# Extra clock-keeping matmuls on the TensorE across the gating, routing, expert and result-summing phases

A Trainium2 kernel in raw Bass, reviewed for correctness before it was run.

## The reference

~~~python
import numpy as np
import jax
import jax.numpy as jnp
def _softmax(x, axis=-1):
    return jax.nn.softmax(x, axis=axis)
def _gelu(x):
    return jax.nn.gelu(x, approximate=True)
def _silu(x):
    return jax.nn.silu(x)
def _sigmoid(x):
    return jax.nn.sigmoid(x)
def _layernorm(x, axis=-1, eps=1e-05):
    m = jnp.mean(x, axis=axis, keepdims=True)
    v = jnp.var(x, axis=axis, keepdims=True)
    return (x - m) / jnp.sqrt(v + eps)
def _scatter_add(tgt, idx, src, axis=0):
    return tgt.at[idx].add(src)
def _segment_sum(src, seg, n):
    return jax.ops.segment_sum(src, seg, n)
kernel_name = 'mk_decoder_postln_d1_seqx_r8_d3d1ed'
def setup_inputs(seed: int=0):
    np.random.seed(seed)
    _w = jnp.asarray
    def _rec_inputs():
        import jax
        import jax.numpy as jnp
        _rk = jax.random.key(seed)
        x = 7.22e-05 + 1 * jax.random.normal(jax.random.fold_in(_rk, 1), (64, 64, 256), jnp.float32)
        _lenS = 64 - jax.random.randint(jax.random.fold_in(_rk, 7), (64,), 0, max(1, 64 // 4) + 1, jnp.int32)
        _lenS2 = 64 - jax.random.randint(jax.random.fold_in(_rk, 8), (64,), 0, max(1, 64 // 4) + 1, jnp.int32)
        _ctx_2048P = jax.random.normal(jax.random.fold_in(_rk, 11), (64, 16, 256), jnp.float32)
        _ctx_2048c = jax.random.dirichlet(jax.random.fold_in(_rk, 511), 0.3 * jnp.ones((16,), jnp.float32), (64, 64))
        _ctx_2048t = jnp.einsum('bsk,bkd->bsd', _ctx_2048c, _ctx_2048P)
        _ctx_2048t = _ctx_2048t * jax.lax.rsqrt(jnp.mean(jnp.square(_ctx_2048t)) + 1e-12) * 0.953939
        ctx_2048 = 4.13588e-05 + 0.999923 * (_ctx_2048t + 0.3 * jax.random.normal(jax.random.fold_in(_rk, 611), (64, 64, 256), jnp.float32))
        return (x, ctx_2048)
    x, ctx_2048 = _rec_inputs()
    def _L0_attn_setup():
        import jax, jax.numpy as jnp
        import numpy as np
        B, S, D, H = (2, 256, 256, 16)
        HD = D // H
        NEG = jnp.float32(-1000000000.0)
        key = jax.random.key(seed)
        ks = jax.random.split(key, 6)
        slopes = np.array([2 ** (-8.0 * (i + 1) / H) for i in range(H)], dtype=np.float32)
        return {'hidden_states': jax.random.normal(ks[0], (B, S, D), jnp.float32), 'qkv_w': jax.random.normal(ks[1], (3 * D, D), jnp.float32) * (1.0 / np.sqrt(D)), 'qkv_b': jax.random.normal(ks[2], (3 * D,), jnp.float32) * 0.01, 'out_w': jax.random.normal(ks[3], (D, D), jnp.float32) * (1.0 / np.sqrt(D)), 'out_b': jax.random.normal(ks[4], (D,), jnp.float32) * 0.01, 'alibi_slopes': jnp.asarray(slopes)}
    _L0_attn_all = _L0_attn_setup()
    _L0_attn_in = {k: v for k, v in _L0_attn_all.items() if k in ('qkv_w', 'qkv_b', 'out_w', 'out_b', 'alibi_slopes')}
    del _L0_attn_all
    def _L0_xattn_setup():
        import jax, jax.numpy as jnp
        import numpy as np
        B, S, DIM, HD = (4, 128, 256, 128)
        H = DIM // HD
        GN_EPS = 0.001
        def _decay_masks(n_heads, seq_len):
            gam = 1.0 - 2.0 ** (-5.0 - jnp.arange(n_heads, dtype=jnp.float32))
            idx = jnp.arange(seq_len, dtype=jnp.float32)
            expo = idx[None, :] - idx[:, None]
            D = jnp.where(expo[None, :, :] <= 0, gam[:, None, None] ** expo[None, :, :], 0.0)
            return D / jnp.sqrt(D.sum(axis=-1))[:, None, :]
        key = jax.random.key(seed)
        ks = jax.random.split(key, 8)
        x = jax.random.normal(ks[0], (B, S, DIM), dtype=jnp.float32)
        k = jax.random.normal(ks[1], (B, S, DIM), dtype=jnp.float32)
        v = jax.random.normal(ks[2], (B, S, DIM), dtype=jnp.float32)
        Wh = jax.random.normal(ks[3], (H, HD, HD), dtype=jnp.float32) / np.sqrt(HD)
        wg_w = jax.random.normal(ks[4], (DIM, DIM), dtype=jnp.float32) / np.sqrt(DIM)
        wo_w = jax.random.normal(ks[5], (DIM, DIM), dtype=jnp.float32) / np.sqrt(DIM)
        gn_gamma = jnp.ones((DIM,), dtype=jnp.float32)
        gn_beta = jnp.zeros((DIM,), dtype=jnp.float32)
        return {'x': x, 'k': k, 'v': v, 'Wh': Wh, 'wg_w': wg_w, 'wo_w': wo_w, 'gn_gamma': gn_gamma, 'gn_beta': gn_beta}
    _L0_xattn_all = _L0_xattn_setup()
    _L0_xattn_in = {k: v for k, v in _L0_xattn_all.items() if k in ('Wh', 'wg_w', 'wo_w', 'gn_gamma', 'gn_beta')}
    del _L0_xattn_all
    def _L0_ffn_setup():
        import jax, jax.numpy as jnp
        import numpy as np
        B, S, H = (2, 64, 256)
        E, I, K = (64, 176, 6)
        NS = 2
        SH_I = I * NS
        key = jax.random.key(seed)
        ks = jax.random.split(key, 6)
        s = 0.02
        return {'hidden_states': jax.random.normal(ks[0], (B, S, H), jnp.float32), 'gate_w': jax.random.normal(ks[1], (E, H), jnp.float32) * s, 'experts_w1': jax.random.normal(ks[2], (E, I, H), jnp.float32) * s, 'experts_w2': jax.random.normal(ks[3], (E, H, I), jnp.float32) * s, 'shared_gate_up': jax.random.normal(ks[4], (2 * SH_I, H), jnp.float32) * s, 'shared_down': jax.random.normal(ks[5], (H, SH_I), jnp.float32) * s}
    _L0_ffn_all = _L0_ffn_setup()
    _L0_ffn_in = {k: v for k, v in _L0_ffn_all.items() if k in ('gate_w', 'experts_w1', 'experts_w2', 'shared_gate_up', 'shared_down')}
    del _L0_ffn_all
    return {'x': x, 'ctx_2048': ctx_2048, 'L0_attn_qkv_w': _L0_attn_in['qkv_w'], 'L0_attn_qkv_b': _L0_attn_in['qkv_b'], 'L0_attn_out_w': _L0_attn_in['out_w'], 'L0_attn_out_b': _L0_attn_in['out_b'], 'L0_attn_alibi_slopes': _L0_attn_in['alibi_slopes'], 'L0_xattn_Wh': _L0_xattn_in['Wh'], 'L0_xattn_wg_w': _L0_xattn_in['wg_w'], 'L0_xattn_wo_w': _L0_xattn_in['wo_w'], 'L0_xattn_gn_gamma': _L0_xattn_in['gn_gamma'], 'L0_xattn_gn_beta': _L0_xattn_in['gn_beta'], 'L0_ffn_gate_w': _L0_ffn_in['gate_w'], 'L0_ffn_experts_w1': _L0_ffn_in['experts_w1'], 'L0_ffn_experts_w2': _L0_ffn_in['experts_w2'], 'L0_ffn_shared_gate_up': _L0_ffn_in['shared_gate_up'], 'L0_ffn_shared_down': _L0_ffn_in['shared_down']}
def reference(x, ctx_2048, L0_attn_qkv_w, L0_attn_qkv_b, L0_attn_out_w, L0_attn_out_b, L0_attn_alibi_slopes, L0_xattn_Wh, L0_xattn_wg_w, L0_xattn_wo_w, L0_xattn_gn_gamma, L0_xattn_gn_beta, L0_ffn_gate_w, L0_ffn_experts_w1, L0_ffn_experts_w2, L0_ffn_shared_gate_up, L0_ffn_shared_down):
    import jax
    import jax.numpy as jnp
    def _L0_attn_ref(hidden_states, qkv_w, qkv_b, out_w, out_b, alibi_slopes):
        import jax, jax.numpy as jnp
        import numpy as np
        B, S, D, H = (2, 256, 256, 16)
        HD = D // H
        NEG = jnp.float32(-1000000000.0)
        b, s, d = hidden_states.shape
        qkv = hidden_states @ qkv_w.T + qkv_b
        q, k, v = jnp.split(qkv, 3, axis=-1)
        q = q.reshape(b, s, H, HD)
        k = k.reshape(b, s, H, HD)
        v = v.reshape(b, s, H, HD)
        scale = 1.0 / np.sqrt(HD)
        scores = jnp.einsum('bqhd,bkhd->bhqk', q, k) * scale
        pos = jnp.arange(s)
        rel = (pos[None, :] - pos[:, None]).astype(jnp.float32)
        bias = alibi_slopes[:, None, None] * rel
        causal = pos[None, :] <= pos[:, None]
        scores = jnp.where(causal[None, None], scores + bias[None], NEG)
        attn = jax.nn.softmax(scores, axis=-1)
        out = jnp.einsum('bhqk,bkhd->bqhd', attn, v).reshape(b, s, d)
        out = out @ out_w.T + out_b
        return out
    def _L0_xattn_ref(x, k, v, Wh, wg_w, wo_w, gn_gamma, gn_beta):
        import jax, jax.numpy as jnp
        import numpy as np
        B, S, DIM, HD = (4, 128, 256, 128)
        H = DIM // HD
        GN_EPS = 0.001
        def _decay_masks(n_heads, seq_len):
            gam = 1.0 - 2.0 ** (-5.0 - jnp.arange(n_heads, dtype=jnp.float32))
            idx = jnp.arange(seq_len, dtype=jnp.float32)
            expo = idx[None, :] - idx[:, None]
            D = jnp.where(expo[None, :, :] <= 0, gam[:, None, None] ** expo[None, :, :], 0.0)
            return D / jnp.sqrt(D.sum(axis=-1))[:, None, :]
        b, s, dim = x.shape
        h, hd, _ = Wh.shape
        xh = x.reshape(b, s, h, hd)
        kh = k.reshape(b, s, h, hd)
        vh = v.reshape(b, s, h, hd)
        Q = jnp.einsum('bshd,hde->bshe', xh, Wh)
        K = jnp.einsum('bshd,hde->bshe', kh, Wh)
        V = jnp.einsum('bshd,hde->bshe', vh, Wh)
        scores = jnp.einsum('bshe,bthe->bhst', Q, K) / jnp.sqrt(jnp.float32(hd))
        Dn = _decay_masks(h, s)
        masked = scores * Dn[None, :, :, :]
        A = jnp.maximum(jnp.abs(masked.sum(axis=0)), 1.0)
        O = jnp.einsum('hst,bthe->bshe', A, V).reshape(b, s, dim)
        mu = O.mean(axis=-1, keepdims=True)
        var = O.var(axis=-1, keepdims=True)
        Y = (O - mu) / jnp.sqrt(var + GN_EPS) * gn_gamma + gn_beta
        W = jax.nn.relu(x @ wg_w)
        return W * Y @ wo_w
    def _L0_ffn_ref(hidden_states, gate_w, experts_w1, experts_w2, shared_gate_up, shared_down):
        import jax, jax.numpy as jnp
        import numpy as np
        B, S, H = (2, 64, 256)
        E, I, K = (64, 176, 6)
        NS = 2
        SH_I = I * NS
        orig_shape = hidden_states.shape
        x = hidden_states.reshape(-1, orig_shape[-1])
        router_logits = x @ gate_w.T
        probs = jax.nn.softmax(router_logits, axis=-1)
        topk_w, topk_idx = jax.lax.top_k(probs, K)
        topk_w = topk_w / jnp.sum(topk_w, axis=-1, keepdims=True)
        combine = jnp.sum(jax.nn.one_hot(topk_idx, E, dtype=x.dtype) * topk_w[..., None], axis=1)
        h = jax.nn.silu(jnp.einsum('th,eih->tei', x, experts_w1))
        y = jnp.einsum('tei,ehi->teh', h, experts_w2)
        routed_out = jnp.einsum('teh,te->th', y, combine)
        gu = x @ shared_gate_up.T
        g, u = jnp.split(gu, 2, axis=-1)
        shared_out = jax.nn.silu(g) * u @ shared_down.T
        return (routed_out + shared_out).reshape(orig_shape)
    x = _layernorm(x + _L0_attn_ref(x, L0_attn_qkv_w, L0_attn_qkv_b, L0_attn_out_w, L0_attn_out_b, L0_attn_alibi_slopes), axis=-1)
    x = _layernorm(x + _L0_xattn_ref(x, ctx_2048, ctx_2048, L0_xattn_Wh, L0_xattn_wg_w, L0_xattn_wo_w, L0_xattn_gn_gamma, L0_xattn_gn_beta), axis=-1)
    x = _layernorm(x + _L0_ffn_ref(x, L0_ffn_gate_w, L0_ffn_experts_w1, L0_ffn_experts_w2, L0_ffn_shared_gate_up, L0_ffn_shared_down), axis=-1)
    return x
_drawn_inputs = setup_inputs
def setup_inputs(seed=0):
    import zlib
    import numpy as np
    out = dict(_drawn_inputs(seed))
    spreads = {'L0_xattn_gn_gamma': (1.0, 0.2), 'L0_xattn_gn_beta': (0.0, 0.1)}
    factors = {'L0_attn_qkv_b': 4.73,
     'L0_attn_out_b': 6.032,
     'L0_ffn_gate_w': 3.251,
     'L0_ffn_experts_w1': 3.101,
     'L0_ffn_experts_w2': 3.077,
     'L0_ffn_shared_gate_up': 2.843,
     'L0_ffn_shared_down': 2.843}
    for name, (base, spread) in spreads.items():
        noise = np.random.default_rng([zlib.crc32(name.encode()), seed]).standard_normal(out[name].shape)
        drawn = base * np.exp(spread * noise) if base else spread * noise
        out[name] = jnp.asarray(drawn.astype(out[name].dtype))
    for name, factor in factors.items():
        out[name] = (out[name] * factor).astype(out[name].dtype)
    return out
~~~

## The kernel before

This version passed the check below.

Parts that the change does not touch are left out, as marked.

~~~python
from contextlib import ExitStack
import math
import numpy as np
import concourse.bass as bass
from concourse import mybir
F32 = mybir.dt.float32
BF16 = mybir.dt.bfloat16
I32 = mybir.dt.int32
U32 = mybir.dt.uint32
ACT = mybir.ActivationFunctionType
ALU = mybir.AluOpType
AX = mybir.AxisListType.X
P = 128
B, S, D = 64, 64, 256
T = B * S
NT = T // P
H, HD = 16, 16
VD = HD + 1
RH = 2
E, I, K = 64, 176, 6
IC = I // 2
SH = 2 * I
SC = 3
SE = (0, P, SH - P)
BLOCKS = T * K // P + E
FILL = 4
BW = BLOCKS + 8
WS1, WS2 = 4, 8
ROW = D + 3 * K
NOWHERE = 1 << 20
SPARE = BLOCKS - 1
HUGE = 3e38
CHOSEN = 1 << 16
ORD = NT + 1
ORDER = [8 * m + 2 * g + par for g in range(4) for m in range(2) for par in range(2)]
LN_EPS, GN_EPS = 1e-5, 1e-3
PAGE = ("need", "start", "filled", "beyond", "taken", "base", "place", "moved", "kept", "top")
PER_TILE = {"pt_ready": 2, "pt_evac": 2, "w1_copied": 4, "w2_copied": 4, "h_ready": 2, "gu_ready": 2, "uplace_done": 2, "page_steps": len(PAGE), "y_evac": 4}
IM = 128
IR = I - IM
IQ = 64
W1 = 2 * (IM + IQ)
UW = W1 + 2 * D
QUAD_CREDIT = {"ux_evac": 4, "silu_done": 5, "y_evac": 6}
CREDIT = 6
def decoder_layer(nc, a, out):
    listd = nc.dram_tensor("expert_rows", ((BLOCKS + 1) * P, ROW), F32, kind="Internal").ap()
    yd = nc.dram_tensor("expert_results", (T * K, D), F32, kind="Internal").ap()
    with ExitStack() as ctx:
        def sb(name, shape, dt=F32):
            return ctx.enter_context(nc.sbuf_tensor(name, shape, dt))
        sems = {}
        def sem(name):
            if name not in sems:
                sems[name] = ctx.enter_context(nc.semaphore(name))
# ... lines 56 to 61 left out
        def clipped(name, t):
            return ev(name, min(t, NT - 1) if isinstance(t, int) else t)
        def half(name, t, h):
            return sem(name), (t + CREDIT) * 2 + h + 1
# ... lines 66 to 85 left out
        def but_last(f):
            def stage(k, u):
                if not (isinstance(k, int) and 2 * k + u == NT - 1):
                    f(k, u)
            return stage
# ... lines 91 to 100 left out
        def quads(eng, lags, looked_up=(), table=None, per=1, top=1 << 12, deep=4, looped=None, begin=None, last=None):
# ... lines 102 to 105 left out
            def run(k_of, wanted, words=None, then=None, lags=lags, is_last=lambda x: False):
                for s in range(2):
                    of_lag = {l: words[l][s] for l in words} if words else {}
                    for n, (l, f) in enumerate(lags):
                        if wanted(s - l):
                            k, u = k_of(s - l), (s - l) % 2
                            if last and f in last and is_last(s - l):
                                last[f](k, u)
                            elif f in looked_up:
# ... lines 115 to 117 left out
                            else:
                                f(k, u)
                        if n == 0 and then is not None:
                            then(s)
            for g in range(deep // 2):
# ... lines 123 to 148 left out
        qkv_consts, bias_consts = ("wqkv", "bqk", "kpar"), ("rel", "slopes", "causal")
        first_consts = ("ident", "wout", "bout", "bv", "wht", "tri_f")
        kc = "(c p) n -> p c n"
        ident = const("ident", a["ident"], [P, P])
        wqkv = const("wqkv", a["wqkv_t"].rearrange(kc, p=P), [P, 2, 3 * D])
        bqk = const("bqk", a["b_qk"], [P, 4])
# ... lines 155 to 159 left out
        wout = const("wout", a["wout_t"].rearrange(kc, p=P), [P, 2, D])
        bout = const("bout", a["b_out"], [P, D])
        wht = const("wht", a["wh_t"].rearrange("h e d -> e h d"), [P, RH, P])
        wh = const("wh", a["wh"].rearrange("h d e -> d h e"), [P, RH, P])
# ... lines 164 to 296 left out
        psum = ctx.enter_context(nc.psum_tensor("psum", [P, 8, 512], F32))
# ... lines 298 to 307 left out
        ps_ad = psum[:, 5, 0:RH * S].rearrange("p (h s) -> p h s", h=RH)
        ps_z, ps_w = bank(0), psum[:, 0, D:2 * D].rearrange("p (c n) -> p c n", c=2)
        ps_co, ps_ct, ps_cr, ps_sd = psum[:, 1, 0:D], bank(2), psum[:, 3, 0:D], psum[:, 3, D:2 * D]
        ps_lg, ps_before, ps_total = (psum[:, 4, i * E:(i + 1) * E] for i in range(3))
        ps_x2t, ps_g, ps_u = bank(5), bank(6, SC), bank(7, SC)
        ps_taken = psum[0:E, 4, 0:NT]
        ps_start, ps_cum, ps_exp = psum[0:E, 5, 0:E], psum[0:E, 5, E:2 * E + 1], psum[:, 4, E:E + BW]
# ... lines 315 to 317 left out
        ps_last = [psum[:, v % 2, v // 2 * D:(v // 2 + 1) * D] for v in range(4)]
        ps_hm, ps_hr = psum[:, 2, :], psum[:, 3, 0:2 * P]
        ps_uy = psum[:, 4:8, 0:D]
        ps_sum = [psum[:, i, 0:D] for i in range(4)]
# ... lines 322 to 334 left out
        def prime(eng, *names):
            for name in names:
                n = primed[0]
                primed[0] += 1
                eng.dma_start(junk[0:1, n:n + 1], a["ident"][0:1, n:n + 1]).then_inc(sem(name), 16)
        def rows_landed(k, u):
            return sem(f"scatter{u}"), 16 * K * (k + 1)
# ... lines 342 to 357 left out
        def _(sp):
# ... lines 359 to 367 left out
            def fill(k, u):
                for i in range(2):
                    sp.dma_start(listd[bass.ds((2 * (2 * k + u) + i) * FILL * P, FILL * P), :]
                                 .rearrange("(h p) n -> p h n", p=P), zeros[:]).then_inc(sem("filled"), 16)
                if isinstance(k, int) and 2 <= 2 * k + u < 6:
                    for dst, src in late_consts[2 * k + u - 2::4]:
                        sp.dma_start(dst, src).then_inc(sem("late_consts"), 16)
# ... lines 375 to 438 left out
        def _(pe):
# ... lines 440 to 443 left out
            pe.wait_ge(sem("qkv_consts"), n_qkv)
            def keep_clock(into, moving, n=1):
                for i in range(n):
                    pe.matmul(into, ident[:], moving, start=True, stop=True)
            def project_v(k, u):
                t = 2 * k + u
                pe.wait_ge(*ev("v_evac", t - 1))
                pe.wait_ge(*ev("ot_evac", t - 3))
                if isinstance(t, int) and t == 1:
                    pe.wait_ge(sem("first_consts"), n_first)
                    for h in range(RH):
# ... lines 455 to 474 left out
            def prob_transpose(h):
                def stage(k, u):
# ... lines 477 to 480 left out
                    for g in range(4):
                        g2 = 4 * h + g
                        q = pe.transpose(ps_pt[:, g, :], prob[u][:, 2 * g2:2 * g2 + 2, :]
                                         .rearrange("p a s -> p (a s)"), ident[:])
                    q.then_inc(sem("pt_ready"), 1)
                return stage
# ... lines 487 to 494 left out
            def scores(k, u):
# ... lines 496 to 499 left out
                pe.wait_ge(*ev("mxt_evac", t - 6))
                if not isinstance(t, int) or t > 6:
                    pe.wait_ge(*ev("a_kept", t - 7))
                for m in range(2):
# ... lines 504 to 510 left out
            def out_transpose(k, u):
# ... lines 512 to 514 left out
                for c in range(2):
                    q = pe.transpose(ps_ot[:, c, :], on[u][:, c * P:(c + 1) * P], ident[:])
                q.then_inc(sem("ot_ready"), 1)
            def attend(k, u):
# ... lines 519 to 528 left out
            def b_transpose(k, u):
# ... lines 530 to 533 left out
                for c in range(2):
                    q = pe.transpose(ps_bt[:, c, :], xb[u][:, c * P:(c + 1) * P], ident[:])
                q.then_inc(sem("xbt_ready"), 1)
            def b_mix(k, u):
                t = 2 * k + u
                pe.wait_ge(*ev("xbt_evac", t))
                pe.wait_ge(*ev("mxt_evac", t - 1))
                if isinstance(t, int) and t == 0:
                    pe.wait_ge(sem("m2_done"), 1)
                for h in range(RH):
                    q = pe.matmul(ps_bm[:, h, :], m2[:, h, :], slot(xtall, t)[:, h, :], start=True, stop=True)
                q.then_inc(sem("mxt_ready"), 1)
            def b_scores(k, u):
                t = 2 * k + u
                pe.wait_ge(*ev("mxt_evac", t))
                pe.wait_ge(*ld("cbt_ld", k, u))
                pe.wait_ge(*clipped("s_read", t + 6))
                pe.wait_ge(*ev("a_kept", t - 1))
                for h in range(RH):
                    for b in range(2):
                        own = slice(b * S, (b + 1) * S)
                        q = pe.matmul(ps_a[own, h, :], cbt[u][:, h, own], mxt[u][:, h, own], start=True, stop=True)
                q.then_inc(sem("a_added"), 1)
            tiles(pe, [(1, project_v), (8, b_scores), (6, b_transpose), (7, b_mix), (2, prob_transpose(0)), (4, out_project),
                       (1, scores), (2, prob_transpose(1)), (3, out_transpose), (0, project_qk), (2, attend)], until=0)
            at(project_v, NT - 1)
            at(b_scores, NT - 8)
            at(b_transpose, NT - 6)
            at(b_mix, NT - 7)
            at(scores, NT - 1)
            at(prob_transpose(0), NT - 2)
            at(out_transpose, NT - 3)
            at(prob_transpose(1), NT - 2)
            pe.wait_ge(*ev("s_read", NT - 1))
            at(out_project, NT - 4)
            at(attend, NT - 2)
            at(b_scores, NT - 7)
            at(b_transpose, NT - 5)
            at(b_mix, NT - 6)
            at(prob_transpose(0), NT - 1)
            at(out_transpose, NT - 2)
            at(out_project, NT - 3)
            at(prob_transpose(1), NT - 1)
            at(out_project, NT - 2)
            at(attend, NT - 1)
            at(b_scores, NT - 6)
            at(b_transpose, NT - 4)
            at(b_mix, NT - 5)
            at(out_transpose, NT - 1)
            at(b_scores, NT - 5)
            at(out_project, NT - 1)
            at(b_transpose, NT - 3)
            at(b_mix, NT - 4)
            at(b_transpose, NT - 2)
            at(b_scores, NT - 4)
            at(b_mix, NT - 3)
            keep_clock(ps_pt[:, 0, :], ident[:], 2)
            at(b_scores, NT - 3)
            at(b_mix, NT - 2)
            at(b_transpose, NT - 1)
            at(b_scores, NT - 2)
            at(b_mix, NT - 1)
            keep_clock(ps_pt[:, 0, :], ident[:], 2)
            at(b_scores, NT - 1)
            keep_clock(ps_pt[:, 0, :], ident[:], 2)
            pe.wait_ge(*ev("ln1_sum", NT - 1))
            pe.wait_ge(sem("late_consts"), n_late)
            pe.wait_ge(*ev("a_kept", NT - 1))
            for h in range(RH):
                q = pe.matmul(ps_ad[:, h, :], pair[:], adiag[:, h, :], start=True, stop=True)
            q.then_inc(sem("ad_ready"), 1)
            def c_gate(k, u):
                t = 4 * k + u
                pe.wait_ge(*ev("w_evac", t - 1))
                for m in range(2):
                    for c in range(2):
                        pe.matmul(ps_w[:, m, :], wg[:, c, m * P:(m + 1) * P], slot(xtall, t)[:, c, :],
                                  start=c == 0, stop=c == 1)
            def c_z(k, u):
                pe.wait_ge(*ld("cn_ld", k, u))
                for h in range(RH):
                    q = pe.matmul(ps_z[:, h, :], cn[u][:, h * P:(h + 1) * P], abd[:, h, :], start=True, stop=True)
                q.then_inc(sem("zw_ready"), 1)
            def c_z_gate(k, u):
                c_gate(k, u)
                c_z(k, u)
            def c_out(k, u):
                t = 2 * k + u
                pe.wait_ge(*ev("z_evac", t))
                pe.wait_ge(*ev("gn_done", t - 1))
                for h in range(RH):
                    q = pe.matmul(ps_co[:, h * P:(h + 1) * P], zt[u][:, h, :], wh[:, h, :], start=True, stop=True)
                q.then_inc(sem("co_ready"), 1)
            def c_transpose(k, u):
                t = 2 * k + u
                pe.wait_ge(*ev("gn_done", t))
                pe.wait_ge(*ev("yt_done", t - 1))
                for c in range(2):
                    q = pe.transpose(ps_ct[:, c, :], ln["gn", u][5][:, c * P:(c + 1) * P], ident[:])
                q.then_inc(sem("ct_ready"), 1)
            def c_project(k, u):
                t = 2 * k + u
                pe.wait_ge(*ev("gt_done", t))
                pe.wait_ge(*ev("xsh_done", t - 4))
                for c in range(2):
                    q = pe.matmul(ps_cr, gt[u][:, c, :], wo[:, c, :], start=c == 0, stop=c == 1)
                q.then_inc(sem("cr_ready"), 1)
            def x2_transpose(k, u):
                t = 4 * k + u
                pe.wait_ge(*ev("ln2_done", t))
                pe.wait_ge(*ev("x2t_evac", t - 1))
                for c in range(2):
                    q = pe.transpose(ps_x2t[:, c, :], row[u][:, c * P:(c + 1) * P], ident[:])
                q.then_inc(sem("x2t_ready"), 1)
            def router(k, u):
                t = 2 * k + u
                pe.wait_ge(*ev("x2t_evac", t))
                pe.wait_ge(*ev("rank_read", t - 1))
                for c in range(2):
                    q = pe.matmul(ps_lg, x2t[u][:, c, :], wgate[:, c, :], start=c == 0, stop=c == 1)
                q.then_inc(sem("lg_ready"), 1)
            def ranks(k, u):
                t = 2 * k + u
                pe.wait_ge(*ev("mask_done", t))
                for ps, w in ((ps_before, tri), (ps_total, ones)):
                    q = pe.matmul(ps, w[:], chosen[u][:], start=True, stop=True)
                q.then_inc(sem("rank_ready"), 1)
            def shared_up(g):
                ps = (ps_g, ps_u)[g]
                def stage(k, u):
                    t = 2 * k + u
                    if g == 0:
                        pe.wait_ge(*ev("x2t_evac", t))
                        pe.wait_ge(*ev("sg_done", t - 1))
                    else:
                        pe.wait_ge(*ev("sh_done", t - 1))
                    for m in range(SC):
                        for c in range(2):
                            col = g * SH + SE[m]
                            q = pe.matmul(ps[:, m, :], sgu[:, c, col:col + P], x2t[u][:, c, :],
                                          start=c == 0, stop=c == 1)
                    q.then_inc(sem("gu_ready"), 1)
                return stage
            def shared_down(k, u):
                t = 2 * k + u
                pe.wait_ge(*ev("sh_done", t))
                pe.wait_ge(*ev("xsh_done", t - 1))
                pe.wait_ge(*clipped("ln2_sum", t + 3))
                for m in range(SC):
                    q = pe.matmul(ps_sd, sh[u][:, m, :], sdn[:, m, :], start=m == 0, stop=m == SC - 1)
                q.then_inc(sem("sd_ready"), 1)
            at(c_gate, 0, 4)
            pe.wait_ge(sem("abd_done"), 2)
            at(c_z, 0, 4)
            at(c_out, 0)
            at(c_z_gate, 1, 4)
            at(c_transpose, 0)
            at(c_out, 1)
            at(c_z_gate, 2, 4)
            at(c_project, 0)
            at(c_transpose, 1)
            at(c_out, 2)
            at(c_z_gate, 3, 4)
            at(c_project, 1)
            at(x2_transpose, 0, 4)
            at(c_transpose, 2)
            at(router, 0)
            at(c_out, 3)
            at(c_z_gate, 4, 4)
            at(ranks, 0)
            at(c_project, 2)
            at(x2_transpose, 1, 4)
            at(c_transpose, 3)
            at(router, 1)
            at(c_out, 4)
            at(shared_up(0), 0)
            at(shared_up(1), 0)
            tiles(pe, [(0, c_z_gate), (4, two(ranks)), (2, two(c_project)), (3, x2_transpose), (0, two(c_out)),
                       (1, two(c_transpose)), (3, two(router)), (4, two(but_last(shared_up(0)))), (5, two(shared_down)),
                       (4, two(but_last(shared_up(1))))], 4, until=4, since=5)
            pe.wait_ge(*paged("kept", NT - 1))
            pe.matmul(ps_taken, kept_pages[:], ident[:, 0:NT], start=True, stop=True).then_inc(sem("taken_ready"), 1)
            pe.wait_ge(sem("pages_done"), 1)
            pe.matmul(ps_start, tri_f[0:E, 0:E], pages_of, start=True, stop=True)
            pe.matmul(ps_cum, pages_of, tri_f[0:E, 0:E + 1], start=True, stop=True).then_inc(sem("cum_ready"), 1)
            shared_up(0)((NT - 1) // 2, (NT - 1) % 2)
            pe.wait_ge(sem("own_b_done"), 1)
            for h in range(2):
                pe.matmul(ps_exp[h * E:(h + 1) * E, :], ones_f[0:E, :], before_b, start=True, stop=True)
            pe.matmul(ps_first, starts, own_b, start=True, stop=True).then_inc(sem("first_ready"), 1)
            shared_up(1)((NT - 1) // 2, (NT - 1) % 2)
            pe.wait_ge(sem("page_list_done"), 2)
            pe.matmul(ps_page, page_list, own_b, start=True, stop=True).then_inc(sem("page_ready"), 1)
            pe.wait_ge(sem("found_done"), 1)
            pe.matmul(ps_order, ones_f[0:ORD, :], found, start=True, stop=True).then_inc(sem("order_ready"), 1)
            pe.wait_ge(sem("counted"), 1)
            page_rounds = rounds_of(pe)
            pe.wait_ge(sem("tables"), 1)
            keep_clock(ps_hm[:, 0:D], bout[:], 4)
            shared_down((NT - 1) // 2, (NT - 1) % 2)
            keep_clock(ps_hm[:, 0:D], bout[:], 6)
            def down_main(u, v, ps):
                pe.matmul(ps[v], uhm[:, 4 * u + v, :], uw[:, 4 * u + v, 2 * (IM + IQ) + D:UW], start=True, stop=False)
            def down_rest(u, v, ps):
                own = slice(v % 2 * IQ, v % 2 * IQ + IR)
                return pe.matmul(ps[v], uhr[own, 2 * u + v // 2, :],
                                 uw[own, 4 * u + v, 2 * (IM + IQ):2 * (IM + IQ) + D], start=False, stop=True)
            def b_down_last(k, u):
                q = 2 * k + u
                pe.wait_ge(*quad("silu_done", q))
                pe.wait_ge(*quad("y_evac", q - 2))
                pe.wait_ge(*ev("w2_copied", q))
                for v in range(4):
                    down_main(u, v, ps_last)
                    m = down_rest(u, v, ps_last)
                m.then_inc(sem("y_ready"), 1)
            def b_down(k, u):
                q = 2 * k + u
                pe.wait_ge(*quad("silu_done", q))
                pe.wait_ge(*quad("y_evac", q - 1))
                pe.wait_ge(*ev("w2_copied", q))
                for v in range(4):
                    down_main(u, v, ps_y)
                for v in range(4):
                    m = down_rest(u, v, ps_y)
                m.then_inc(sem("y_ready"), 1)
            def b_up(k, u):
                q = 2 * k + u
                pe.wait_ge(*quad("ux_evac", q))
                pe.wait_ge(*quad("silu_done", q - 1))
                pe.wait_ge(*ev("w1_copied", q))
                if isinstance(k, int) and q == 0:
                    pe.wait_ge(*ev("xsh_done", NT - 1))
                for j in range(2):
                    for c in range(2):
                        for h in range(2):
                            v = 2 * j + h
                            m = pe.matmul(ps_hr[h * IQ:(h + 1) * IQ, j * P:(j + 1) * P],
                                          uw[:, 4 * u + v, c * (IM + IQ) + IM:(c + 1) * (IM + IQ)],
                                          uxt[:, 8 * u + 2 * v + c, :], start=c == 0, stop=c == 1)
                m.then_inc(sem("h_ready"), 1)
                for v in range(4):
                    for c in range(2):
                        m = pe.matmul(ps_hm[:, v * P:(v + 1) * P], uw[:, 4 * u + v, c * (IM + IQ):c * (IM + IQ) + IM],
                                      uxt[:, 8 * u + 2 * v + c, :], start=c == 0, stop=c == 1)
                m.then_inc(sem("h_ready"), 1)
            def b_x_t(k, u):
                q = 2 * k + u
                pe.wait_ge(sem(f"ur_ld{u}"), 64 * (k + 1))
                pe.wait_ge(*quad("ux_evac", q - 1))
                for v in range(4):
                    for c in range(2):
                        m = pe.transpose(ps_ux[:, v // 2, (2 * (v % 2) + c) * P:(2 * (v % 2) + c + 1) * P],
                                         ur[:, 4 * u + v, c * P:(c + 1) * P], ident[:])
                m.then_inc(sem("ux_ready"), 1)
            quads(pe, [(1, b_x_t), (4, b_down), (2, b_up)], looped=page_rounds, last={b_down: b_down_last})
            def sum_results(k, u):
                t = 4 * k + u
                pe.wait_ge(*ld("y6_ld", k, u))
                pe.wait_ge(*ev("ln3_sum", t - 4))
                for j in range(K):
                    m = pe.matmul(ps_sum[u], ident[:], y6[u][:, j, :], start=j == 0, stop=j == K - 1)
                m.then_inc(sem("es_ready"), 1)
            tiles(pe, [(0, sum_results)], ways=4)
        @block.scalar
        def _(act):
            load_consts(act, "qkv_consts", qkv_consts[1:])
            load_consts(act, "bias_consts", bias_consts)
            act.preload_act_table(ACT.Exp)
            credit(act, "v_evac", "ln1_done", "gn_done", "ln2_done", "ln3_done", "q_evac", "exp_done", "pt_evac", "ot_evac", "xbt_evac", "z_evac", "w_evac", "yt_done",
                   "x2t_evac", "lg_evac", "ntop_done", "above_done", "tope_done", "th_done",
                   "silu_done", "y_evac", "pair_root", "ln3_root")
            act.wait_ge(sem("qkv_consts"), n_qkv)
            act.activation(bqs[:], bqk[:, 0:2], ACT.Copy, scale=float(HD) ** -0.5).then_inc(sem("bqs_done"), 1)
            act.wait_ge(sem("bqs_done"), 1)
            act.wait_ge(sem("vbd_zeroed"), 6)
            def load_xt(k, u):
                t = 2 * k + u
                if not isinstance(t, int) or t >= 2:
                    act.wait_ge(*ev("v_ready", t - 2))
                    load(act, xt[u][:], a["x_t"][:, bass.ds(t * P, P)].rearrange("(c p) n -> p c n", p=P), f"xt_ld{u}")
            def norm_apply(name, t, u, src, dst=None):
                act.wait_ge(*ev(name + "_rstd", t))
                _, _, _, _, rs, y = ln[name, u]
                act.activation(y[:] if dst is None else dst, src, ACT.Identity, bias=shift[name, u][1][:],
                               scale=rs[:]).then_inc(sem(name + "_done"), 1)
            def apply1(k, u):
                act.wait_ge(*ev("xb_kept", 2 * k + u - 2))
                act.wait_ge(*ev("xbt_ready", 2 * k + u - 2))
                norm_apply("ln1", 2 * k + u, u, ln["ln1", u][0][:], xb[u][:])
            def q_evac(k, u):
                t = 2 * k + u
                act.wait_ge(*ev("k_evac", t))
                act.wait_ge(*ev("s_ready", t - 2))
                for m in range(2):
                    q = act.activation(qt[u][:, m, :], ps_q[m], ACT.Identity, bias=bqs[:, m:m + 1], scale=float(HD) ** -0.5)
                q.then_inc(sem("q_evac"), 1)
            def exps(k, u):
                t = 2 * k + u
                act.wait_ge(*ev("centred", t))
                act.activation(prob[u][:], prob[u][:], ACT.Exp).then_inc(sem("exp_done"), 1)
            def pt_evac(h):
                def stage(k, u):
                    t = 2 * k + u
                    if h == 0:
                        act.wait_ge(*ev("o_ready", t - 2))
                    act.wait_ge(*half("pt_ready", t, h))
                    act.activation(pt[u][:, 4 * h:4 * h + 4, :], ps_pt, ACT.Copy).then_inc(sem("pt_evac"), 1)
                return stage
            def v_evac(k, u):
                t = 2 * k + u
                act.wait_ge(*ev("v_ready", t))
                act.wait_ge(*ev("o_ready", t - 2))
                if isinstance(t, int) and t == 1:
                    act.wait_ge(sem("first_consts"), n_first)
                    act.wait_ge(sem("m2_ready"), 1)
                    act.activation(m2[:], ps_ot, ACT.Copy).then_inc(sem("m2_done"), 1)
                for par in range(2):
                    own = slice(par * S, (par + 1) * S)
                    q = act.activation(vbd[u][own].rearrange("p b (g a d) -> p b g a d", a=2, d=VD)[:, :, :, par, 0:HD],
                                       ps_v[own].rearrange("p b (g d) -> p b g d", d=HD), ACT.Copy)
                q.then_inc(sem("v_evac"), 1)
            def ot_evac(k, u):
                t = 2 * k + u
                act.wait_ge(*ev("ot_ready", t))
                act.wait_ge(*ev("r_ready", t - 2))
                for c in range(2):
                    q = act.activation(ot[u][:, c, :], ps_ot[:, c, :], ACT.Identity, bias=bv[:, c:c + 1])
                q.then_inc(sem("ot_evac"), 1)
            def xbt_evac(k, u):
                t = 2 * k + u
                act.wait_ge(*ev("xbt_ready", t))
                act.activation(slot(xtall, t), ps_bt, ACT.Copy).then_inc(sem("xbt_evac"), 1)
            tiles(act, [(3, exps), (2, v_evac), (2, q_evac), (7, xbt_evac), (3, pt_evac(0)), (0, load_xt), (6, apply1),
                        (3, pt_evac(1)), (4, ot_evac)], until=1)
            at(exps, NT - 2)
            at(q_evac, NT - 1)
            at(xbt_evac, NT - 6)
            at(v_evac, NT - 1)
            at(pt_evac(0), NT - 2)
            at(pt_evac(1), NT - 2)
            at(apply1, NT - 5)
            at(ot_evac, NT - 3)
            at(exps, NT - 1)
            at(xbt_evac, NT - 5)
            at(pt_evac(0), NT - 1)
            at(ot_evac, NT - 2)
            at(pt_evac(1), NT - 1)
            at(apply1, NT - 4)
            at(apply1, NT - 3)
            at(xbt_evac, NT - 4)
            at(ot_evac, NT - 1)
            at(apply1, NT - 2)
            at(xbt_evac, NT - 3)
            at(xbt_evac, NT - 2)
            at(apply1, NT - 1)
            at(xbt_evac, NT - 1)
            act.wait_ge(sem("late_consts"), n_late)
            def z_evac(k, u):
                t = 2 * k + u
                act.wait_ge(*ev("zw_ready", t))
                act.wait_ge(*ev("co_ready", t - 2))
                act.activation(zt[u][:], ps_z, ACT.Copy).then_inc(sem("z_evac"), 1)
            def w_evac(k, u):
                t = 2 * k + u
                act.wait_ge(*ev("zw_ready", t))
                act.wait_ge(*ev("gt_done", t - 2))
                act.activation(wt[u][:], ps_w, ACT.Relu).then_inc(sem("w_evac"), 1)
            def pair_sqrt(t, u):
                act.wait_ge(*clipped("gn_ve", t))
                act.wait_ge(*ev("ln2_ve", t - 2))
                act.wait_ge(*ev("pair_rstd", t - 2))
                act.activation(pair_rt[u][:], pair_ve[u][:], ACT.Sqrt).then_inc(sem("pair_root"), 1)
            def pair_root(k, u):
                pair_sqrt(2 * k + u, u)
            def group_apply(k, u):
                t = 2 * k + u
                act.wait_ge(*ev("ct_ready", t - 2))
                act.wait_ge(*ev("pair_done", t))
                act.activation(ln["gn", u][5][:], ps_co, ACT.Identity, bias=pair_sh[u][:, 0:1],
                               scale=pair_rs[u][:, 0:1]).then_inc(sem("gn_done"), 1)
            def apply2(k, u):
                t = 4 * k + u
                if isinstance(t, int) and t >= NT - 2:
                    pair_sqrt(t + 2, u % 2)
                if not isinstance(k, int) or k > 0:
                    act.wait_ge(*rows_landed(k - 1, u))
                act.wait_ge(*ev("xsh_done", t - 4))
# ... lines 922 to 959 left out
            def th_g(k, u):
                t = 2 * k + u
                act.wait_ge(*half("gu_ready", t, 0))
                act.wait_ge(*ev("sg_done", t - 2))
                act.activation(th[u], ps_g, ACT.Tanh, scale=0.5).then_inc(sem("th_done"), 1)
            def exp_table(k, u):
                act.preload_act_table(ACT.Exp)
# ... lines 967 to 1012 left out
            def load_rows(k, u, *pages_of_two):
                q = 2 * k + u
                if isinstance(k, int) and q == 0:
                    for v in range(4):
                        act.wait_ge(*rows_landed(NT // 4 - 1, v))
                act.wait_ge(*ev("ux_ready", q - 2))
                act.wait_ge(*ev("uplace_done", q - 2))
                settle(act)
                for v in range(2 if isinstance(k, int) and q == 0 else 4):
                    word = pages_of_two[v // 2]
                    page = word >> 8 if v % 2 else word & 255
# ... lines 1024 to 1033 left out
            def silu(k, u):
# ... lines 1035 to 1038 left out
                act.wait_ge(*half("h_ready", q, 1))
                act.activation(uhm[:, 4 * u:4 * u + 4, :], ps_hm.rearrange("p (b n) -> p b n", b=4), ACT.Silu)\
                   .then_inc(sem("silu_done"), 1)
            quads(act, [(5, y_evac), (0, load_rows), (3, silu)], (load_rows,), order, 2, 1 << 16, 6, page_rounds,
# ... lines 1043 to 1061 left out
        def _(pool):
# ... lines 1063 to 1066 left out
            for h in range(2):
                pool.dma_start(junk[0:1, 12 + h:13 + h], a["ident"][0:1, h:h + 1]).then_inc(sem(f"y_out{h}"), 16)
            pool.wait_ge(sem("pool_const"), 4)
            credit(pool, "xnb_done", "ln1_rstd", "ln1_var", "ln1_pow")
# ... lines 1071 to 1085 left out
            def add_bias(k, u):
                t = 2 * k + u
                pool.wait_ge(*ld("xn_ld", k, u))
                pool.wait_ge(*ev("ln1_sum", t - 2))
                pool.tensor_tensor(xnb[u][:], xn[u][:], bout[:], ALU.add).then_inc(sem("xnb_done"), 1)
            tiles(pool, [(0, add_bias), (2, rstd("ln1", 0))])
            pool.wait_ge(sem("filled"), 16 * 2 * NT)
# ... lines 1093 to 1115 left out
        def _(dve):
# ... lines 1117 to 1206 left out
            def keep_a(k, u):
                t = 2 * k + u
                dve.wait_ge(*ev("a_added", t))
                dve.wait_ge(*ev("a_kept", t - 1))
                if isinstance(t, int) and t == 0:
                    dve.memset(adiag[:], 0.0).then_inc(sem("bias_done"), 1)
                    dve.wait_ge(sem("bias_done"), 2)
# ... lines 1214 to 1263 left out
            dve.wait_ge(sem("first_consts"), n_first)
            dve.scalar_tensor_tensor(tri[:], ident[:], float(CHOSEN), tri_f[:], ALU.mult, ALU.add).then_inc(sem("zeroed"), 1)
            dve.memset(fill[:], 0.0)
            dve.memset(kept_pages[:], 0.0)
# ... lines 1268 to 1368 left out
            def page_beyond(k, u):
                if isinstance(k, int) and NT - 3 <= 2 * k + u <= NT - 2:
                    pair_inverse(2 * k + u + 3, (u + 1) % 2)
                    pair_product(2 * k + u + 3, (u + 1) % 2)
# ... lines 1373 to 1389 left out
            def page_kept(k, u):
                t = 2 * k + u
                dve.wait_ge(*paged("taken", t))
                dve.scalar_tensor_tensor(kept_pages[:], taken_now[:], ident[:, bass.ds(t, 1)], kept_pages[:], ALU.mult, ALU.add)\
                   .then_inc(sem("page_steps"), 1)
            def page_top(k, u):
# ... lines 1396 to 1398 left out
            def destinations(k, u):
                t = 4 * k + u
                dve.wait_ge(*paged("top", t))
                if not isinstance(k, int) or k > 0:
                    dve.wait_ge(*rows_landed(k - 1, u))
                dve.tensor_scalar(dest[u][:], top_place[:, 0:K], float(-CHOSEN - P), None, ALU.add).then_inc(sem("dest_done"), 1)
            def shared_gate(k, u):
                t = 2 * k + u
                dve.wait_ge(*ev("th_done", t))
                dve.wait_ge(*ev("sh_done", t - 2))
                dve.scalar_tensor_tensor(sg[u], th[u], 1.0, ps_g, ALU.add, ALU.mult).then_inc(sem("sg_done"), 1)
            def shared_mul(k, u):
                t = 2 * k + u
# ... lines 1412 to 1547 left out
            def ux_evac(k, u):
# ... lines 1549 to 1554 left out
                m.then_inc(sem("ux_evac"), 1)
                if isinstance(k, int) and q == 0:
                    add_shared((NT - 1) // 4, (NT - 1) % 4)
            def place_match(k, u):
# ... lines 1559 to 1580 left out
            def copy_up_later(k, u, group):
                if not (u == 0 and isinstance(k, int) and k == 0):
                    copy_up(k, u, group)
            copy_up(0, 0, dve.value_load(packed[0:1, 0:1], min_val=0, max_val=(1 << 12) - 1))
# ... lines 1585 to 1634 left out
def _shape_constants():
# ... lines 1636 to 1642 left out
    dec_t = np.tile(dec.transpose(2, 0, 1), (2, 1, 1))
    tok = np.arange(NT)[None, :, None] * P + p[:, None, None]
    return {
        "ident": np.eye(P),
        "k_parity": np.stack([(p // HD) % 2 == 0, (p // HD) % 2 == 1], 1),
        "rel": np.where(seen, k - q, 0),
# ... lines 1649 to 1657 left out
def kernel(x, ctx_2048, L0_attn_qkv_w, L0_attn_qkv_b, L0_attn_out_w, L0_attn_out_b, L0_attn_alibi_slopes,
# ... lines 1659 to 1694 left out
    aps = {n: nc.dram_tensor("in_" + n, v.shape, F32, kind="ExternalInput").ap() for n, v in arrays.items()}
    out = nc.dram_tensor("out_rows", (T, D), F32, kind="ExternalOutput").ap()
# ... lines 1697 to 1700 left out
~~~

## The change

The change keeps the PE array's clock from falling back during waits by issuing dummy matmuls whose results are never read. It adds twelve after the first `ranks`, eight after `ranks` of tile `NT - 2`, and twenty-four between the expert quads and `sum_results`. It also raises the run after the last `shared_down` from six to eleven. Each run targets a PSUM region meant to be idle at that point, and the next real matmul there, if any, overwrites it with `start=True`.

~~~diff
--- before.py
+++ after.py
@@ -657,8 +657,10 @@
                 pe.wait_ge(*ev("mask_done", t))
                 for ps, w in ((ps_before, tri), (ps_total, ones)):
                     q = pe.matmul(ps, w[:], chosen[u][:], start=True, stop=True)
                 q.then_inc(sem("rank_ready"), 1)
+                if isinstance(k, int) and t == NT - 2:
+                    keep_clock(ps_z[:, 0, :], ident[:], 8)
             def shared_up(g):
                 ps = (ps_g, ps_u)[g]
                 def stage(k, u):
                     t = 2 * k + u
@@ -700,8 +702,9 @@
             at(router, 0)
             at(c_out, 3)
             at(c_z_gate, 4, 4)
             at(ranks, 0)
+            keep_clock(ps_g[:, 0, :], ident[:], 12)
             at(c_project, 2)
             at(x2_transpose, 1, 4)
             at(c_transpose, 3)
             at(router, 1)
@@ -730,9 +733,9 @@
             page_rounds = rounds_of(pe)
             pe.wait_ge(sem("tables"), 1)
             keep_clock(ps_hm[:, 0:D], bout[:], 4)
             shared_down((NT - 1) // 2, (NT - 1) % 2)
-            keep_clock(ps_hm[:, 0:D], bout[:], 6)
+            keep_clock(ps_hm[:, 0:D], bout[:], 11)
             def down_main(u, v, ps):
                 pe.matmul(ps[v], uhm[:, 4 * u + v, :], uw[:, 4 * u + v, 2 * (IM + IQ) + D:UW], start=True, stop=False)
             def down_rest(u, v, ps):
                 own = slice(v % 2 * IQ, v % 2 * IQ + IR)
@@ -793,8 +796,9 @@
                 pe.wait_ge(*ev("ln3_sum", t - 4))
                 for j in range(K):
                     m = pe.matmul(ps_sum[u], ident[:], y6[u][:, j, :], start=j == 0, stop=j == K - 1)
                 m.then_inc(sem("es_ready"), 1)
+            keep_clock(ps_uy[:, 3, :], bout[:], 24)
             tiles(pe, [(0, sum_results)], ways=4)
         @block.scalar
         def _(act):
             load_consts(act, "qkv_consts", qkv_consts[1:])
~~~

## The check

The check is the build for the chip, then a run in the instruction-level simulator with its race detector on. The run must end, and the outputs must be finite and agree with the reference within bounds. The ways it can end:

A. it passes
B. a data race: two accesses to the same memory (SBUF, PSUM or DRAM) that nothing orders, a PSUM bank conflict among them
C. a semaphore race: a wait that different increments can meet, or an increment or clear that is not ordered with a wait and can change what the wait sees
D. deadlock or hang: instructions wait on each other for ever, whether the build finds the cycle, the simulator stops, or the run times out
E. NaN or inf turns up in an output or on the way
F. wrong values: finite, but they differ from the reference by more than the check allows
G. a read of memory that was never written or still holds another tile's data, or an access out of bounds
H. the build refuses the kernel: no space, an operand or instruction that the hardware rules do not allow, or a check of the builder such as low-precision accumulation
I. the chip stops the program with an error

## The review, before the run

`keep_clock` issues `pe.matmul(into, ident[:], moving, start=True, stop=True)` with no wait and no increment. Semaphore counts therefore cannot change. The main new hazard is a PE write into a bank that ACT or DVE may still be reading. The Trainium skill's PSUM page says a same-bank, same-quadrant access by two engines is a collision even for different bytes.

**Shapes and dtypes.** `ps_z[:, 0, :]` and `ps_g[:, 0, :]` are 128 columns against `ident`. `ps_hm[:, 0:D]` and `ps_uy[:, 3, :]` are 256 columns against `bout`. All are fp32, within one bank, and the constants were loaded long before. Safe.

**Twelve into `ps_g` (bank 6) after `at(ranks, 0)`.**
- Before the gating phase PE has waited for `ln1_sum`, `a_kept` and `s_read` of `NT - 1`.
- `router(0)` then waited for `x2t_evac(0)` on ACT, and `ranks(0)` for `mask_done(0)`, so the attention-phase readers are behind it.
- `th_g` needs `gu_ready` from `shared_up`, and `shared_up(0)` follows in PE order with `start=True`. Safe.

**Eight into `ps_z` (bank 0) at t = 30.**
- NT = 32 and `ranks` has lag 4, so this is step 34, in the unrolled tail.
- `c_out(31)` at step 31 waited for `z_evac(31)`.
- `ps_w` shares the bank. `c_project(31)` at step 33 waited for `gt_done(31)`, which needs the gate from `w_evac(31)`.
- No later gating matmul fills bank 0. Safe.

**Six to eleven into `ps_hm` (bank 2).** The place in program order is the same, after `pe.wait_ge(sem("tables"), 1)` and ten existing dummies. `b_up` overwrites it later. Safe.

**Twenty-four into `ps_uy[:, 3, :]` (bank 7) after the quads.** This place deserves the least trust.
- `ps_uy = psum[:, 4:8, 0:D]` has four D-wide slots in banks 4 to 7. This matches the four outputs `b_down` writes through `ps_y`; `ps_hm`, `ps_hr` and `ps_last` occupy banks 2, 3 and 0 to 1.
- Ordinary `b_down(q)` protects that region with `pe.wait_ge(*quad("y_evac", q - 1))`.
- Let Q be the number of quads. `b_down_last(Q-1)` goes to `ps_last` instead, and so waits only for `quad("y_evac", q - 2)`, that is `y_evac(Q-3)`.
- The other waits do not cover `y_evac(Q-2)`. ACT runs `[(5, y_evac), (0, load_rows), (3, silu)]`. `silu(Q-1)` falls at step Q+2, after `y_evac(Q-3)`, while `y_evac(Q-2)` falls at step Q+3. `silu_done(Q-1)` thus precedes `y_evac(Q-2)` on ACT.
- `w2_copied(Q-1)` tracks weight copies and has no evident reason to follow that evacuation.
- After eight matmuls in banks 0 and 1, PE meets the new `keep_clock` with no wait. ACT's read of bank 7 for quad Q-2 and PE's write to it are unordered.

Before the change, nothing touched PSUM there until `sum_results`. That waits for `ld("y6_ld", k, u)`, a load of finished results that must come after every evacuation. The new matmuls sit in front of that wait.

Timing may hide the clash, since eight 256-column fp32 matmuls probably outlast `y_evac(Q-2)`. Elapsed time is not an ordering, and a detector that follows semaphores will report it. Bank 2 would have been safe, because `silu_done(Q-1)` is already waited for. A wait on the last `ps_y` evacuation would also repair it.

**Other outcomes.** No wait was added, so there is no deadlock. Dummy data is finite and never read in program order, so NaN or wrong values could come only through the race. The remaining doubt is the omitted body of `quads` and the definition of `ps_y`: a wait in the epilogue would order the pair.

Chances: A 24, B 70, C 1, D 1, E 1, F 1, G 1, H 1, I 0.

Forecast: B

## The result

The version failed with a data race.

~~~text
PsumBankConflict: PSUM bank conflict (core 0): Activation READ(psum) and the earlier PE WRITE(psum) both use PSUM bank 7, partitions 0-31, and nothing orders them: the earlier instruction is PE instruction #5079 and engine Activation is only synchronized with PE instructions through #5069. Two engines may not access one 2048-byte PSUM bank within the same 32-partition quadrant at the same time, reads included and whether or not their bytes overlap (here partitions 0-127 on PE and 0-127 on Activation): the bank is one single-ported RAM per partition and the hardware does not arbitrate. On trn2 the NEFF runs to completion and NRT reports TRAINIUM_NC_ERROR_TYPE_PSUM_COLLISION (NRT_EXEC_COMPLETED_WITH_ERR, code 1004), a colliding read can return corrupted data and a colliding Activation or DVE write is mostly dropped; measured for every pairing of a PE write, an Activation read or write and a DVE read or write in one block, clean across quadrants and across banks. Order the two with a semaphore wait, or put them on different banks. (neuron-cc's scheduler fences such pairs, in a pass concourse does not run; Tile serializes the accesses to each PSUM bank.)
Prior Instruction I-3181 :  PE Matmult out=[dt.float32@psum_set+3584:[[4096, 128], [1, 256]]] in=[dt.float32@c_bout_set:[[256, 128], [1, 256]], dt.float32@c_ident_set:[[128, 128], [1, 128]]] start_tensor_calc=True stop_tensor_calc=True tile_size=(128, 128) tile_position=(0, 0) 
Current Instruction I-4968 : ACT Activation out=[dt.float32@arena_set+17664:[[19008, 128], [1, 256]]] in=[dt.float32@psum_set+3584:[[4096, 128], [1, 256]], 0, dt.float32@uweight0_set+3:[[4, 128], [1, 1]], 0] func=ActivationFunctionType.Identity  update:S[y_evac]++1
~~~

## The repair

A later version passed the same check. Against the failing version:

~~~diff
--- before.py
+++ after.py
@@ -791,19 +791,19 @@
                 m.then_inc(sem("ux_ready"), 1)
             quads(pe, [(1, b_x_t), (4, b_down), (2, b_up)], looped=page_rounds, last={b_down: b_down_last})
             def sum_results(k, u):
                 t = 4 * k + u
                 pe.wait_ge(*ld("y6_ld", k, u))
                 pe.wait_ge(*ev("ln3_sum", t - 4))
                 for j in range(K):
                     m = pe.matmul(ps_sum[u], ident[:], y6[u][:, j, :], start=j == 0, stop=j == K - 1)
                 m.then_inc(sem("es_ready"), 1)
-            keep_clock(ps_uy[:, 3, :], bout[:], 24)
+            keep_clock(ps_hm[:, 0:D], bout[:], 24)
             tiles(pe, [(0, sum_results)], ways=4)
         @block.scalar
         def _(act):
             load_consts(act, "qkv_consts", qkv_consts[1:])
             load_consts(act, "bias_consts", bias_consts)
             act.preload_act_table(ACT.Exp)
             credit(act, "v_evac", "ln1_done", "gn_done", "ln2_done", "ln3_done", "q_evac", "exp_done", "pt_evac", "ot_evac", "xbt_evac", "z_evac", "w_evac", "yt_done",
                    "x2t_evac", "lg_evac", "ntop_done", "above_done", "tope_done", "th_done",
                    "silu_done", "y_evac", "pair_root", "ln3_root")
~~~

## Why

**The line.** The fault is the added `keep_clock(ps_uy[:, 3, :], bout[:], 24)`. The PE operand in the message identifies it. The write goes to `psum_set+3584`, which is 7 × 512, so bank 7 at column 0. It is 256 columns wide, with `bout` and `ident` as inputs. `ps_uy = psum[:, 4:8, 0:D]` makes index 3 bank 7. No other printed line multiplies `bout` into that bank: the other `bout` dummies go to `ps_hm`, and `b_down` moves `uw`.

**The reader.** ACT reads the same 256 columns of bank 7. One of its operands is a per-partition value from `uweight0` at offset 3, and it increments `y_evac`. This is slot 3 of an evacuation with u = 0.

**Why nothing orders them.** Let Q be the number of quads.
- PE runs `b_down(Q-2)` at step Q+2 and `b_down_last(Q-1)` at step Q+3. The dummies follow directly.
- `b_down_last` writes `ps_last` (banks 0 and 1). Of the evacuations it therefore waits only for `quad("y_evac", q - 2)`, which is y_evac(Q-3). Ordinary `b_down` waits for `q - 1`.
- It also waits for `silu_done(Q-1)`. ACT's list is `[(5, y_evac), (0, load_rows), (3, silu)]`. `silu(Q-1)` runs at step Q+2 and `y_evac(Q-2)` at step Q+3, so `silu_done(Q-1)` does not cover that evacuation.
- Its third wait is `w2_copied(Q-1)`, whose producer is not printed in full. The message that nothing orders the pair shows that this wait does not cover the read either.
- `keep_clock` adds no wait.

PE may therefore overwrite bank 7 while `y_evac(Q-2)` has yet to read it.

By elimination the reported read belongs to quad Q-2. Earlier evacuations are covered by the wait for y_evac(Q-3), and the last quad's results are in banks 0 and 1.

**The tool's numbers.** The message gives PE instruction #5079 against synchronization through #5069. That distance fits a last known PE point at the end of `b_down(Q-2)`, then the eight matmuls of `b_down_last`, then an early dummy. Which dummy it is depends on what the counter counts, which is not shown.

Before the change no such pair existed. The next PSUM write was in `sum_results`, behind `pe.wait_ge(*ld("y6_ld", k, u))`.

**The repair.** One line changes: the target becomes `ps_hm[:, 0:D]`, bank 2. `silu` reads `ps_hm` on ACT, and PE has already waited for `silu_done(Q-1)` in `b_down_last`. ACT issues its silus in order, so the earlier ones are covered too. The next write to bank 2 is PE's own `sum_results`, later in program order with `start=j == 0`. This is a cure: the region's last reader is now ordered before the dummies by a wait that already existed. The 24 dummies and their missing wait are unchanged.

The other three additions have nothing to do with the fault: twelve into `ps_g`, eight into `ps_z`, and eleven instead of six into `ps_hm`. They stand unchanged in the version that passed.

Adding a wait for y_evac(Q-2) before the original line should also order the pair; not run.

**Not settled.** Parts of `quads`, the bodies of `quad` and `y_evac`, and the definition of `ps_y` are left out. That Q is even is inferred from `uweight0`. The message also does not show what values ACT would have received.

## On a chip

It can do harm on a chip. The tool message and the Trainium skill's page "PSUM — Partial Sum Buffer" both say that overlapping accesses by two engines to one bank and quadrant raise a collision error and can return wrong data to the reader. From the code, a dummy that lands wholly before the read would also replace slot 3's expert results with `bout`, because both use the same columns; whether either happens in a given run depends on timing that no run here measured.

## The review in hindsight

The review was right in letter, line, bank and engine pair. The deciding step was to ask what `b_down_last` does not wait for: "`b_down_last(Q-1)` goes to `ps_last` instead, and so waits only for `quad("y_evac", q - 2)`". It then placed `silu(Q-1)` and `y_evac(Q-2)` on ACT by their lags, which removed one of the two other waits that might have covered the read; the other, `w2_copied(Q-1)`, it could only judge unlikely to do so. It also named bank 2 as safe with the reason that makes the repair work.

One real flaw is the remark "Timing may hide the clash, since eight 256-column fp32 matmuls probably outlast `y_evac(Q-2)`." The estimate ignores when ACT starts that evacuation. The message lists the PE write as the earlier access and the ACT read as the later one, which gives the estimate no support.

The review said that wrong values could come through the race, but not how. Both operands cover the same 256 columns of bank 7, so the dummy could overwrite results not yet read.

## What to carry to other kernels

A matmul whose result nobody reads is still a PSUM write, and every earlier access to that bank by another engine, in the quadrants it writes, must be ordered before it and every later one after it. When filler work is added after a pipeline, check the waits of the pipeline's last stage rather than those of its steady state: a last stage that writes to other banks may wait for one evacuation fewer. A target to look at first is a bank whose last reader PE has already waited for, as bank 2 was here; check also that it holds no data still to be read and no open accumulation, and what touches it next.
